# A change to a kernel

A Trainium2 kernel in raw Bass. Each change is traced through the code before it is run; then its result is given, and at the end why.

## The inputs

The reference program's inputs, by name, type and shape:

~~~text
x: float32 [3327, 256]
adj: int32 [3327, 3327]
L0_gnn_W_self: float32 [256, 256]
L0_gnn_b_self: float32 [256]
L0_gnn_W_nb: float32 [256, 256]
L0_gnn_b_nb: float32 [256]
L0_gnn_W_comb: float32 [512, 256]
L0_gnn_b_comb: float32 [256]
L0_ffn_W_q: float32 [256, 2048]
L0_ffn_keys: float32 [8, 128, 2, 128]
L0_ffn_down_embed: float32 [32768, 256]
L0_ffn_up_embed: float32 [32768, 256]
~~~

## The kernel

This version passes the check below. Parts that the changes do not touch are left out, as marked.

~~~python
from contextlib import ExitStack
import numpy as np
import concourse.bass as bass
from concourse import mybir
from concourse.alu_op_type import AluOpType as ALU
ACT = mybir.ActivationFunctionType
AX = mybir.AxisListType
F32, F16, BF16, I32 = mybir.dt.float32, mybir.dt.float16, mybir.dt.bfloat16, mybir.dt.int32
P = 128
D = 256
KD = D // P
HEADS, KEYS, TOPK = 8, 128, 16
EPS = 1e-5
TINY = 1e-30
UP = 2048.0
TAKEN = -(2.0 ** 127)
RECTS = [(0, 1, 16), (1, 1, 8), (2, 2, 5), (4, 4, 3), (8, 8, 1)]
SLOTS = [(i0 + a) * TOPK + b for i0, ni, nj in RECTS for a in range(ni) for b in range(nj)]
S = len(SLOTS)
assert all(i * TOPK + j in SLOTS for i in range(TOPK) for j in range(TOPK) if (i + 1) * (j + 1) <= TOPK)
def graph_and_experts(nc, x, adj_t, wself_t, wnb_t, wcomb, bcols, bcomb, wq_t, keys_t, down_t, up, out):
    N = x.shape[0]
    T = (N + P - 1) // P
    LAST = N - (T - 1) * P
    CA = 20
    PH = 2 * HEADS
    assert T % 2 == 0
    GROUPS = [(T * g // 4, T * (g + 1) // 4) for g in range(4)]
    with ExitStack() as ctx:
        def sb(name, shape, dt=F32):
            return ctx.enter_context(nc.sbuf_tensor(name, shape, dt))
        def psum(name, shape, dt=F32):
            return ctx.enter_context(nc.psum_tensor(name, shape, dt))
        def sem(name):
            return ctx.enter_context(nc.semaphore(name))
# ... lines 36 to 135 left out
        inv_ready, mask_act, mask_rest = sem("inv_ready"), sem("mask_act"), sem("mask_rest")
        agg_done, deg_step, rdeg_ready, aggn_ready = sem("agg_done"), sem("deg_step"), sem("rdeg_ready"), sem("aggn_ready")
        tp_done, lhs_ready, ob_done, r1_ready, x1_ready = (
            sem("tp_done"), sem("lhs_ready"), sem("ob_done"), sem("r1_ready"), sem("x1_ready"))
# ... lines 140 to 153 left out
        def wait_apart(eng, s, value, own):
            eng.wait_ge(s, value)
            eng.sem_inc(own, 1)
        def tiles_loop(eng, first, last, offsets, step):
            lo_i = 2 - min(offsets) + (-min(offsets)) % 2
            n2 = (T - 1 - max(offsets) - lo_i + 1) // 2
            for i in range(first, lo_i):
                step(i, i % 2, lambda off, i=i: 0 <= i + off < T)
            with eng.Fori(lo_i // 2, lo_i // 2 + n2) as pair:
                step(pair * 2, 0, lambda off: True)
                step(pair * 2 + 1, 1, lambda off: True)
            for i in range(lo_i + 2 * n2, last + 1):
                step(i, i % 2, lambda off, i=i: 0 <= i + off < T)
        def loads(t, b):
            return 8 * (t - b) + 16
        def at_least(eng, s, value):
            if type(value) is not int or value > 0:
                eng.wait_ge(s, value)
        block = ctx.enter_context(nc.Block())
        @block.sync
        def _(sp):
            def load_x(g):
                t0, t1 = GROUPS[g]
                if t1 < T:
                    sp.dma_start(xs[:, t0:t1, :],
                                 x[t0 * P:t1 * P, :].rearrange("(t p) d -> p t d", p=P)).then_inc(x_in[g], 16)
                    return
                sp.dma_start(xs[:, t0:T - 1, :],
                             x[t0 * P:(T - 1) * P, :].rearrange("(t p) d -> p t d", p=P)).then_inc(x_in[g], 16)
                sp.wait_ge(zeroed, 1)
                sp.dma_start(xs[0:LAST, T - 1, :], x[(T - 1) * P:N, :]).then_inc(x_in[g], 16)
            def load_small():
                sp.dma_start(wc_in, wcomb.rearrange("(c p) d -> p c d", p=P)).then_inc(small_in, 16)
                sp.dma_start(wn_in[:], wnb_t.rearrange("(c p) d -> p c d", p=P)).then_inc(small_in, 16)
                sp.dma_start(ws_in, wself_t.rearrange("(c p) d -> p c d", p=P)).then_inc(small_in, 16)
                sp.dma_start(b_in[:], bcols).then_inc(small_in, 16)
                sp.dma_start(bc_in[:], bcomb).then_inc(small_in, 16)
            def spread_bias():
                sp.wait_ge(cvec_ready, 6)
                sp.dma_start(cbias[:], cpart[:]).then_inc(bias_in, 16)
            def load_raw(t, b):
                at_least(sp, mask_act, t - 1)
                at_least(sp, mask_rest, t - 1)
                sp.dma_start(raw[:, b], adj_t[bass.ds(t, 1)].rearrange("o p c i -> (o p) c i")).then_inc(raw_loaded[b], 16)
            def load_cur(t, b):
                if type(t) is int and t == 0:
                    for ready in xs_ready:
                        sp.wait_ge(ready, 1)
                at_least(sp, tp_done, t - 1)
                at_least(sp, x1_ready, t - 1)
                sp.dma_start(xs_cur[:, b], xs[:, bass.ds(t, 1), :].rearrange("p o d -> p (o d)")).then_inc(xs_loaded[b], 16)
                rows = LAST if type(t) is int and t == T - 1 else P
                sp.dma_start(x_cur[0:rows, b], x[bass.ds(t * P, rows), :]).then_inc(x_loaded[b], 16)
            def store(t, b):
                sp.wait_ge(out_ready, t + 1)
                rows = LAST if type(t) is int and t == T - 1 else P
                sp.dma_start(out[bass.ds(t * P, rows), :], out_sb[0:rows, b]).then_inc(stored[b], 16)
            def step(i, b, live):
                if live(5):
                    load_raw(i + 5, 1 - b)
                if live(3) and not (type(i) is int and i == -3):
                    load_cur(i + 3, 1 - b)
                if live(-4):
                    store(i - 4, b)
            load_x(0)
            load_x(1)
            load_small()
            load_x(2)
            load_x(3)
            load_raw(0, 0)
            sp.dma_start(wq_in, wq_t).then_inc(fold_in, 16)
            sp.dma_start(keys_in, keys_t).then_inc(fold_in, 16)
            load_cur(0, 0)
            load_raw(1, 1)
            sp.dma_start(down_sb[:], down_t.rearrange("(c p) s -> p c s", p=P)).then_inc(expert_in, 16)
            sp.dma_start(up_sb[:], up).then_inc(expert_in, 16)
            spread_bias()
            tiles_loop(sp, -3, T + 3, (-4, 5), step)
            for b in range(2):
                sp.wait_ge(stored[b], 8 * T)
        @block.gpsimd
        def _(pool):
# ... lines 236 to 245 left out
            def rstd_of_x(g):
                r = slice(*GROUPS[g])
                pool.wait_ge(stats_x, GROUPS[g][1])
                pool.tensor_scalar(rs0[:, r], mv[:, r, 1], EPS, UP ** -2, ALU.add, ALU.mult).then_inc(rstd_x, 1)
                pool.wait_ge(rstd_x, 4 * g + 1)
                pool.tensor_tensor(rs1[:, r], rs0[:, r], neg_half[:, r], ALU.pow).then_inc(rstd_x, 1)
                pool.wait_ge(rstd_x, 4 * g + 2)
                pool.tensor_tensor(rs0[:, r], mv[:, r, 0], rs1[:, r], ALU.mult).then_inc(rstd_x, 1)
                pool.wait_ge(rstd_x, 4 * g + 3)
                pool.tensor_scalar(shift_x[:, r], rs0[:, r], -1.0, None, ALU.mult).then_inc(rstd_x, 1)
            def low_of_x(g):
                r = slice(*GROUPS[g])
                pool.wait_ge(hi_ready[g], 1)
                pool.tensor_tensor(lo[:, r], xs[:, r], hi[:, r, 0:D], ALU.subtract).then_inc(lo_ready[g], 1)
            def pairs(t, b):
                wait_apart(pool, ranked, 4 * t + 4, apart_pool)
                slot = 0
                for i0, ni, nj in RECTS:
                    o = cand[:, b, :, slot:slot + ni * nj].rearrange("p h (i j) -> p h i j", j=nj)
                    sx = s16[:, b, 0, :, i0:i0 + ni].rearrange("p h (i o) -> p h i o", o=1)
                    sy = s16[:, b, 1, :, 0:nj].rearrange("p h (o j) -> p h o j", o=1)
                    last = pool.tensor_tensor(o, sx.to_broadcast([P, HEADS, ni, nj]),
                                              sy.to_broadcast([P, HEADS, ni, nj]), ALU.add)
                    slot += ni * nj
                last.then_inc(cand_ready, 1)
            def fall(t, b):
                at_least(pool, e1_ready, t)
                wait_apart(pool, cand_ready, t + 1, apart_pool)
                pool.tensor_tensor(below[:], cand[:, b], cand[:, b, :, 0:1].to_broadcast([P, HEADS, S]),
                                   ALU.subtract).then_inc(below_ready, 1)
            def fall_top(t):
                at_least(pool, e16_ready, t)
                wait_apart(pool, top_ready, t + 1, apart_pool)
                pool.tensor_tensor(drop[:], top[:], top[:, :, 0:1].to_broadcast([P, HEADS, TOPK]),
                                   ALU.subtract).then_inc(drop_ready, 1)
            def weigh(t):
                def chain(n):
                    wait_apart(pool, pool_step, 5 * t + n, apart_pool)
                pool.wait_ge(e1_ready, t + 1)
                wait_apart(pool, taken_ready, t + 1, apart_pool)
                pool.tensor_tensor(sel[:], e1[:], taken[:], ALU.mult).then_inc(pool_step, 1)
                chain(1)
                wait_apart(pool, zrec_ready, t + 1, apart_pool)
                pool.tensor_tensor(prob[:], sel[:],
                                   zrec[:].rearrange("p (h o) -> p h o", o=1).to_broadcast([P, HEADS, S]),
                                   ALU.mult).then_inc(pool_step, 1)
            def sum_heads(t):
                def chain(n):
                    wait_apart(pool, pool_step, 5 * t + n, apart_pool)
                chain(2)
                pool.tensor_tensor(half4, prob[:, 0:4], prob[:, 4:8], ALU.add).then_inc(pool_step, 1)
                chain(3)
                pool.tensor_tensor(half2, half4[:, 0:2], half4[:, 2:4], ALU.add).then_inc(pool_step, 1)
                chain(4)
                pool.tensor_tensor(coef[:], half2[:, 0], half2[:, 1], ALU.add).then_inc(pool_step, 1)
                chain(5)
            def scale_by_gelu(t, b):
                at_least(pool, wt_done, t)
                wait_apart(pool, gelu_ready, t + 2 - b, apart_pool)
                pool.tensor_tensor(w[:], coef[:], gelu_all[:, bass.ds(t, 1), :].rearrange("p o s -> p (o s)"),
                                   ALU.mult).then_inc(w_ready, 1)
            def residual(t, b):
                wait_apart(pool, r1_ready, t + 1, apart_pool)
                wait_apart(pool, x_loaded[b], loads(t, b), apart_pool)
                pool.tensor_tensor(x1[:, bass.ds(t, 1), :].rearrange("p o d -> p (o d)"), r1[:], x_cur[:, b],
                                   ALU.add).then_inc(x1_ready, 1)
            def rstd_of(t):
                at_least(pool, x2_ready, t)
                wait_apart(pool, mv_ready, t + 1, apart_pool)
                pool.tensor_scalar(veps[:], mvb[:, 1:2], EPS, UP ** -2, ALU.add, ALU.mult).then_inc(veps_step, 1)
                wait_apart(pool, veps_step, 2 * t + 1, apart_pool)
                pool.tensor_tensor(rstd[:], veps[:], neg_half[:, 0:1], ALU.pow).then_inc(veps_step, 1)
                wait_apart(pool, veps_step, 2 * t + 2, apart_pool)
                pool.tensor_scalar(shift[:], mvb[:, 0:1], rstd[:], -1.0, ALU.mult, ALU.mult).then_inc(rstd_ready, 1)
            def low_of_x2t(t):
                pool.wait_ge(x2hi_ready, t + 1)
                wait_apart(pool, x2t_ready, t + 1, apart_pool)
                pool.tensor_tensor(x2t_lo[:], x2t[:], x2t_hi[:], ALU.subtract).then_inc(x2lo_ready, 1)
            def finish(t, b):
                if type(t) is not int or t > 1:
                    pool.wait_ge(stored[b], loads(t, b) - 16)
                wait_apart(pool, up_kept, t + 1, apart_pool)
                pool.tensor_tensor(out_sb[:, b], up_keep[:], x1[:, bass.ds(t, 1), :].rearrange("p o d -> p (o d)"),
                                   ALU.add).then_inc(out_ready, 1)
            def mask_part(t, b):
                wait_apart(pool, raw_loaded[b], loads(t, b), apart_pool)
                if type(t) is not int or t > 1:
                    wait_apart(pool, agg_done, t - 1, apart_pool)
                pool.tensor_scalar(mask[:, b, CA:T], raw[:, b, CA:T], 1.0, 0.0, ALU.min,
                                   ALU.max).then_inc(mask_rest, 1)
            def step(i, b, live):
                if live(-1) and not live(0):
                    pairs(i - 1, 1 - b)
                if live(-2):
                    fall_top(i - 2)
                if live(-1) and live(0):
                    pairs(i - 1, 1 - b)
                if live(1) and not (type(i) is int and i == -1):
                    low_of_x2t(i + 1)
                if live(-1):
                    fall(i - 1, 1 - b)
                if live(-2):
                    weigh(i - 2)
                if live(2):
                    residual(i + 2, b)
                if live(-2):
                    sum_heads(i - 2)
                if live(2):
                    rstd_of(i + 2)
                if live(-2):
                    scale_by_gelu(i - 2, b)
                if live(4):
                    mask_part(i + 4, b)
                if live(-3):
                    finish(i - 3, 1 - b)
            rstd_of_x(0)
            rstd_of_x(1)
            low_of_x(0)
            rstd_of_x(2)
            rstd_of_x(3)
            low_of_x(2)
            residual(0, 0)
            rstd_of(0)
            low_of_x2t(0)
            pool.wait_ge(mask_rest, 3)
            tiles_loop(pool, -1, T + 2, (-3, 4), step)
        @block.scalar
        def _(act):
            def keep_wab():
                act.wait_ge(folded, 1)
                act.copy(wab[:, 0:2], tp_ps[:].rearrange("p (a b) k -> p a (b k)", a=2)).then_inc(fold_kept, 1)
                act.wait_ge(folded, 2)
                act.copy(wab[:, 2:4], tp2_ps[:].rearrange("p (a d) -> p a d", a=2)).then_inc(fold_kept, 1)
            def keep_wsim(n):
                act.wait_ge(folded, 4 + n)
                act.copy(wsim[:, n % 2, (n // 2) * 512:(n // 2 + 1) * 512],
                         sim_ps[n % 2][:].rearrange("p a k -> p (a k)")).then_inc(fold_kept, 1)
            def high_of_wsim(g):
                if g == 0:
                    act.wait_ge(scale_step, 2)
                act.activation(wsim_hi[:, :, g * 512:(g + 1) * 512], wsim[:, :, g * 512:(g + 1) * 512], ACT.Copy,
                               scale=wsim_scale[:, 1:2]).then_inc(hi_split, 1)
            def normalise_x(g):
                t0, t1 = GROUPS[g]
                act.wait_ge(rstd_x, 4 * g + 4)
                for t in range(t0, t1):
                    last = act.activation(xs[:, t], xs[:, t], ACT.Identity, bias=shift_x[:, t:t + 1], scale=rs1[:, t:t + 1])
                last.then_inc(xs_ready[g], 1)
            def high_of_x(g):
                r = slice(*GROUPS[g])
                act.wait_ge(xs_ready[g], 1)
                act.copy(hi[:, r, 0:D], xs[:, r]).then_inc(hi_ready[g], 1)
            def mask_inv(t, b):
                act.wait_ge(raw_loaded[b], loads(t, b))
                at_least(act, mask_act, t)
                act.activation(inv[:], raw[:, b, 0:CA], ACT.Relu, bias=1.0, scale=-1.0).then_inc(inv_ready, 1)
            def mask_of(t, b):
                act.wait_ge(inv_ready, t - 2)
                at_least(act, agg_done, t - 1)
                act.activation(mask[:, b, 0:CA], inv[:], ACT.Relu, bias=1.0, scale=-1.0).then_inc(mask_act, 1)
            def mean(t, b):
                act.wait_ge(rdeg_ready, t + 1)
                act.activation(aggn[:], agg_ps[b][:, 0:D], ACT.Copy, scale=rdeg[:, b:b + 1]).then_inc(aggn_ready, 1)
            def keep_lhs(t):
                act.wait_ge(tp_done, t + 1)
                act.copy(lhs4[:], tp_ps[:]).then_inc(lhs_ready, 1)
            def relu(t):
                act.wait_ge(ob_done, t + 1)
                at_least(act, x1_ready, t)
                act.activation(r1[:], ob_ps, ACT.Relu, scale=1.0 / UP).then_inc(r1_ready, 1)
            def normalise(t):
                at_least(act, tp2_done, t)
                wait_apart(act, rstd_ready, t + 1, apart_act)
                act.activation(x2[:], x1[:, bass.ds(t, 1), :].rearrange("p o d -> p (o d)"), ACT.Identity,
                               bias=shift[:], scale=rstd[:]).then_inc(x2_ready, 1)
            def keep_x2t(t):
                act.wait_ge(tp2_done, t + 1)
                act.copy(x2t_hi[:].rearrange("p k n -> p (k n)"), tp2_ps[:, 0:D]).then_inc(x2hi_ready, 1)
                act.copy(x2t[:].rearrange("p k n -> p (k n)"), tp2_ps[:, 0:D]).then_inc(x2t_ready, 1)
            def keep_sim(t, b, g):
                act.wait_ge(sim_done, 4 * t + g + 1)
                at_least(act, ranked, 4 * t - 4)
                act.activation(sim_sb[:, b, 4 * g:4 * g + 4], sim_ps[g % 2][:], ACT.Copy,
                               scale=wsim_scale[:, 2:3]).then_inc(sim_ready, 1)
            def keep_h(t, b):
                if b == 0:
                    at_least(act, gelu_ready, t)
                act.wait_ge(h_done, t + 1)
                act.activation(hpair[:, b], h_ps, ACT.Copy, scale=1.0 / UP).then_inc(h_ready, 1)
            def gelu_two(t):
                wait_apart(act, h_ready, t + 2, apart_act)
                act.activation(gelu_all[:, bass.ds(t, 2), :], hpair[:], ACT.Gelu).then_inc(gelu_ready, 2)
            def exp(t):
                act.wait_ge(below_ready, t + 1)
                at_least(act, pool_step, 5 * t - 4)
                act.activation(e1[:], below[:], ACT.Exp).then_inc(e1_ready, 1)
            def exp_top(t):
                act.wait_ge(drop_ready, t + 1)
                at_least(act, z_step, t)
                act.activation(e16[:], drop[:], ACT.Exp).then_inc(e16_ready, 1)
            def mark(t):
                act.wait_ge(top_ready, t + 1)
                at_least(act, pool_step, 5 * t - 4)
                act.activation(taken[:], rem2[:], ACT.Relu, bias=minus_one[:], scale=2.0 / TAKEN).then_inc(taken_ready, 1)
            def keep_up(t):
                act.wait_ge(up_done, t + 1)
                at_least(act, out_ready, t)
                act.copy(up_keep[:], up_ps[:, 0:D]).then_inc(up_kept, 1)
            def keep_wt(t):
                act.wait_ge(wt_done, t + 1)
                act.copy(wt[:], wt_ps).then_inc(wt_ready, 1)
            def step(i, b, live):
                masking = live(4)
                early = type(i) is int and i < 1
                if early and i < 0:
                    for g in range(4):
                        keep_sim(i + 1, 1 - b, g)
                elif live(1):
                    keep_x2t(i + 1)
                if live(2):
                    keep_lhs(i + 2)
                if early and i == 0:
                    for g in range(4):
                        keep_sim(i + 1, 1 - b, g)
                if live(-2):
                    exp_top(i - 2)
                    exp(i - 2)
                    mark(i - 2)
                if live(-3):
                    keep_up(i - 3)
                if b and live(0):
                    gelu_two(i - 1)
                if masking:
                    mask_inv(i + 4, b)
                if live(1):
                    keep_h(i + 1, 1 - b)
                if live(2):
                    relu(i + 2)
                if masking:
                    mask_of(i + 4, b)
                if live(1) and not early:
                    keep_sim(i + 1, 1 - b, 0)
                if live(2):
                    normalise(i + 2)
                if live(1) and not early:
                    keep_sim(i + 1, 1 - b, 1)
                if live(3):
                    mean(i + 3, 1 - b)
                if live(1) and not early:
                    keep_sim(i + 1, 1 - b, 2)
                    keep_sim(i + 1, 1 - b, 3)
                if live(-2):
                    keep_wt(i - 2)
            high_of_x(0)
            normalise_x(1)
            high_of_x(1)
            keep_wab()
            high_of_x(2)
            normalise_x(3)
            high_of_x(3)
            mean(0, 0)
            keep_wsim(0)
            keep_wsim(1)
            keep_lhs(0)
            keep_wsim(2)
            keep_wsim(3)
            relu(0)
            for n in range(4, PH // 2):
                keep_wsim(n)
            normalise(0)
            keep_x2t(0)
            for g in range(4):
                high_of_wsim(g)
            mean(1, 1)
            tiles_loop(act, -1, T + 2, (-3, 4), step)
        @block.vector
        def _(dve):
            dve.memset(xs[:, T - 1, :], 0.0).then_inc(zeroed, 1)
            dve.memset(minus_one[:], -1.0).then_inc(zeroed, 1)
            def mask_whole(t, b):
                dve.wait_ge(raw_loaded[b], loads(t, b))
                if t > 1:
                    dve.wait_ge(agg_done, t - 1)
                dve.tensor_scalar(mask[:, b, 0:CA], raw[:, b, 0:CA], 1.0, 0.0, ALU.min, ALU.max).then_inc(mask_act, 1)
                dve.tensor_scalar(mask[:, b, CA:T], raw[:, b, CA:T], 1.0, 0.0, ALU.min, ALU.max).then_inc(mask_rest, 1)
            def stats_of_x(g):
                t0, t1 = GROUPS[g]
                dve.wait_ge(x_in[g], 32 if t1 == T else 16)
                for t in range(t0, t1):
                    dve.bn_stats(st6[:, t], xs[:, t]).then_inc(stat_steps, 1)
                for t in range(t0, t1):
                    dve.wait_ge(stat_steps, t + 1)
                    dve.bn_aggr(mv[:, t], st6[:, t]).then_inc(stats_x, 1)
            def normalise_x(g):
                t0, t1 = GROUPS[g]
                dve.wait_ge(rstd_x, 4 * g + 2)
                for t in range(t0, t1):
                    last = dve.tensor_scalar(xs[:, t], xs[:, t], mv[:, t, 0:1], rs1[:, t:t + 1], ALU.subtract, ALU.mult)
                last.then_inc(xs_ready[g], 1)
            def low_of_x(g):
                r = slice(*GROUPS[g])
                dve.wait_ge(hi_ready[g], 1)
                dve.tensor_tensor(lo[:, r], xs[:, r], hi[:, r, 0:D], ALU.subtract).then_inc(lo_ready[g], 1)
            stats_of_x(0)
            stats_of_x(1)
            normalise_x(0)
            stats_of_x(2)
            stats_of_x(3)
            normalise_x(2)
            mask_whole(0, 0)
            low_of_x(1)
            low_of_x(3)
            dve.wait_ge(folded, 3)
            dve.wait_ge(small_in, 80)
            dve.tensor_tensor(cvec[:, 0], up_ps[0:1, 0:D], bc_in, ALU.add).then_inc(cvec_ready, 1)
            for n in range(3):
                dve.wait_ge(cvec_ready, 2 * n + 1)
                dve.tensor_copy(cpart[:, n], cvec[:, n]).then_inc(cvec_ready, 1)
                if n < 2:
                    dve.wait_ge(cvec_ready, 2 * n + 2)
                    dve.tensor_tensor(cvec[:, n + 1], cvec[:, n], cpart[:, n], ALU.subtract).then_inc(cvec_ready, 1)
            def largest(n):
                dve.wait_ge(fold_kept, 3 + n)
                dve.tensor_reduce(max8[:, n:n + 1], wsim[:, n % 2, (n // 2) * 512:(n // 2 + 1) * 512], AX.X, ALU.max,
                                  apply_absolute_value=True).then_inc(max_step, 1)
            def scale_wsim():
                dve.wait_ge(max_step, 8)
                dve.tensor_reduce(max1[:], max8[:], AX.X, ALU.max).then_inc(max_step, 1)
                mask_whole(2, 0)
                dve.wait_ge(max_turned, 1)
                dve.tensor_reduce(max0[:], up_ps[0:1, 0:P], AX.X, ALU.max).then_inc(max_step, 1)
                dve.wait_ge(max_spread, 1)
                dve.tensor_scalar(wsim_scale[:, 0:1], up_ps[:, P:P + 1], TINY, 2.0 ** -15, ALU.max,
                                  ALU.mult).then_inc(scale_step, 1)
                dve.wait_ge(scale_step, 1)
                dve.reciprocal(wsim_scale[:, 1:2], wsim_scale[:, 0:1]).then_inc(scale_step, 1)
                dve.tensor_scalar(wsim_scale[:, 2:3], wsim_scale[:, 0:1], 1.0 / UP, None, ALU.mult).then_inc(scale_step, 1)
            def low_of_wsim(g):
                dve.wait_ge(scale_step, 3)
                dve.wait_ge(hi_split, g + 1)
                dve.scalar_tensor_tensor(out=wsim_lo[:, :, g * 512:(g + 1) * 512],
                                         in0=wsim[:, :, g * 512:(g + 1) * 512], scalar=wsim_scale[:, 1:2],
                                         in1=wsim_hi[:, :, g * 512:(g + 1) * 512], op0=ALU.mult,
                                         op1=ALU.subtract).then_inc(lo_split, 1)
            def count_neighbours(t, b):
                dve.wait_ge(agg_done, t + 1)
                dve.tensor_scalar(deg1[:, b:b + 1], agg_ps[b][:, D:D + 1], 1.0, None, ALU.max).then_inc(deg_step, 1)
            def one_over_count(t, b):
                dve.wait_ge(deg_step, t + 1)
                dve.reciprocal(rdeg[:, b:b + 1], deg1[:, b:b + 1]).then_inc(rdeg_ready, 1)
            count = [0, 0]
            def signal(ins, b):
                count[b] += 1
                ins.then_inc(steps[b], 1)
                return count[b]
            def rank(t, b, sb_, g, *others):
                others = list(others) + [None] * 3
                wait_apart(dve, sim_ready, 4 * t + g + 1, apart_dve)
                if type(t) is not int or t > 1:
                    wait_apart(dve, cand_ready, t - 1, apart_dve)
                rows = range(4 * g, 4 * g + 4)
                best = [s16[:, b, q // HEADS, q % HEADS] for q in rows]
                done = [signal(dve.max(best[k][:, 0:8], sim_sb[:, b, q]), sb_) for k, q in enumerate(rows)]
                if others[0]:
                    others[0]()
                for k, q in enumerate(rows):
                    dve.wait_ge(steps[sb_], done[k])
                    done[k] = signal(dve.match_replace(rest[:, k], best[k][:, 0:8], sim_sb[:, b, q], TAKEN), sb_)
                if others[1]:
                    others[1]()
                for k in range(4):
                    dve.wait_ge(steps[sb_], done[k])
                    last = dve.max(best[k][:, 8:16], rest[:, k])
                    if k < 3:
                        signal(last, sb_)
                last.then_inc(ranked, 1)
                if others[2]:
                    others[2]()
            def take(t, b, sb_, h0):
                hs = range(h0, h0 + 4)
                if h0 == 0:
                    wait_apart(dve, cand_ready, t + 1, apart_dve)
                    if type(t) is not int or t > 0:
                        wait_apart(dve, drop_ready, t, apart_dve)
                        wait_apart(dve, taken_ready, t, apart_dve)
                n = {h: signal(dve.max(top[:, h, 0:8], cand[:, b, h]), sb_) for h in hs}
                for h in hs:
                    dve.wait_ge(steps[sb_], n[h])
                    n[h] = signal(dve.match_replace(rem1[:, h], top[:, h, 0:8], cand[:, b, h], TAKEN), sb_)
                for h in hs:
                    dve.wait_ge(steps[sb_], n[h])
                    n[h] = signal(dve.max(top[:, h, 8:16], rem1[:, h]), sb_)
                for h in hs:
                    dve.wait_ge(steps[sb_], n[h])
                    last = dve.match_replace(rem2[:, h], top[:, h, 8:16], rem1[:, h], TAKEN)
                    if h < HEADS - 1:
                        signal(last, sb_)
                if h0 + 4 == HEADS:
                    last.then_inc(top_ready, 1)
            def sum_top(t):
                dve.wait_ge(e16_ready, t + 1)
                dve.tensor_reduce(zsum[:], e16[:], AX.X, ALU.add).then_inc(z_step, 1)
            def one_over_sum(t):
                at_least(dve, pool_step, 5 * t - 3)
                dve.wait_ge(z_step, t + 1)
                dve.reciprocal(zrec[:], zsum[:]).then_inc(zrec_ready, 1)
            def stats(t):
                wait_apart(dve, x1_ready, t + 1, apart_dve)
                dve.bn_stats(st6b[:], x1[:, bass.ds(t, 1), :].rearrange("p o d -> p (o d)")).then_inc(st_step, 1)
            def mean_and_variance(t):
                wait_apart(dve, st_step, t + 1, apart_dve)
                dve.bn_aggr(mvb[:], st6b[:]).then_inc(mv_ready, 1)
            def step(i, b, live):
                if count[1 - b]:
                    dve.wait_ge(steps[1 - b], count[1 - b])
                    dve.sem_clear(steps[1 - b])
                count[1 - b] = 0
                count[b] = 0
                others = [None] * 6
                if live(-2):
                    others[0:2] = [lambda: sum_top(i - 2), lambda: one_over_sum(i - 2)]
                if live(2):
                    others[2:4] = [lambda: stats(i + 2), lambda: mean_and_variance(i + 2)]
                if live(3):
                    others[4:6] = [lambda: count_neighbours(i + 3, 1 - b), lambda: one_over_count(i + 3, 1 - b)]
                head = type(i) is int and i < 2
                r, rb = (i + 1, 1 - b) if head else (i, b)
                if (live(0) or head) and not (head and i == 1):
                    rank(r, rb, b, 0)
                    rank(r, rb, b, 1, others[0], others[1])
                    rank(r, rb, b, 2, None, others[2], others[3])
                    rank(r, rb, b, 3, others[4], others[5])
                else:
                    for other in others:
                        if other:
                            other()
                if live(-1):
                    take(i - 1, 1 - b, b, 0)
                    take(i - 1, 1 - b, b, 4)
            count_neighbours(0, 0)
            one_over_count(0, 0)
            for n in range(4):
                largest(n)
            mask_whole(1, 1)
            largest(4)
            stats(0)
            mean_and_variance(0)
            for n in range(5, PH // 2):
                largest(n)
            scale_wsim()
            for g in range(4):
                low_of_wsim(g)
            count_neighbours(1, 1)
            one_over_count(1, 1)
            tiles_loop(dve, -1, T + 1, (-2, 3), step)
        @block.tensor
        def _(pe):
            pe.wait_ge(small_in, 80)
            for dst, src, c0 in ((tp_ps[:].rearrange("p (a b) k -> p a (b k)", a=2), wn_in, 2),
                                 (tp2_ps[:].rearrange("p (a d) -> p a d", a=2), ws_in, 0)):
                for m in range(KD):
                    for k in range(KD):
                        mm = pe.matmul(dst[:, m], src[:, k, m * P:(m + 1) * P], wc_in[:, c0 + k], start=(k == 0),
                                       stop=(k == KD - 1))
                mm.then_inc(folded, 1)
            for c in range(4):
                mm = pe.matmul(up_ps[0:1, 0:D], b_in[:, c:c + 1], wc_in[:, c], start=(c == 0), stop=(c == 3))
            mm.then_inc(folded, 1)
            def fold_sim(n):
                if n == 0:
                    pe.wait_ge(fold_in, 32)
                if n > 1:
                    pe.wait_ge(fold_kept, n + 1)
                for a in range(4):
                    q = 4 * (n // 2) + a
                    mm = pe.matmul(sim_ps[n % 2][:, a], wq_in[:, q, (n % 2) * P:(n % 2 + 1) * P], keys_in[:, q],
                                   start=True, stop=True)
                mm.then_inc(folded, 1)
            def aggregate(t, b, c0, c1):
                if c0 == 0:
                    pe.wait_ge(mask_act, t + 1)
                    pe.wait_ge(mask_rest, t + 1)
                    at_least(pe, aggn_ready, t - 1)
                for c in range(c0, c1):
                    if type(t) is int and t == 0:
                        for g in range(len(GROUPS)):
                            if c == GROUPS[g][0]:
                                pe.wait_ge(hi_ready[g], 1)
                                pe.wait_ge(lo_ready[g], 1)
                    if c > 0:
                        pe.matmul(agg_ps[b][:, 0:D], mask[:, b, c], lo[:, c], start=False, stop=False)
                    mm = pe.matmul(agg_ps[b][:, 0:D + 1], mask[:, b, c], hi[:, c, 0:D + 1], start=(c == 0),
                                   stop=(c == T - 1))
                    if c == 0:
                        pe.matmul(agg_ps[b][:, 0:D], mask[:, b, c], lo[:, c], start=False, stop=False)
                return mm
            def turn(t, b):
                pe.wait_ge(aggn_ready, t + 1)
                pe.wait_ge(xs_loaded[b], loads(t, b))
                at_least(pe, lhs_ready, t)
                for k in range(KD):
                    pe.transpose(tp_ps[:, k], aggn[:, k * P:(k + 1) * P], ident[:])
                for k in range(KD):
                    mm = pe.transpose(tp_ps[:, KD + k], xs_cur[:, b, k * P:(k + 1) * P], ident[:])
                mm.then_inc(tp_done, 1)
            def combine(t):
                pe.wait_ge(lhs_ready, t + 1)
                at_least(pe, r1_ready, t)
                pe.matmul(ob_ps, up_rows[:], cbias[:], start=True, stop=False)
                for q in range(4):
                    mm = pe.matmul(ob_ps, lhs4[:, q], wab[:, q], start=False, stop=(q == 3))
                mm.then_inc(ob_done, 1)
            def turn_x2(t):
                pe.wait_ge(x2_ready, t + 1)
                at_least(pe, h_ready, t)
                for k in range(KD):
                    mm = pe.transpose(tp2_ps[:, k * P:(k + 1) * P], x2[:, k * P:(k + 1) * P], ident[:])
                mm.then_inc(tp2_done, 1)
            def similar(t):
                wait_apart(pe, x2lo_ready, t + 1, apart_pe)
                for g in range(4):
                    if type(t) is int and t == 0:
                        pe.wait_ge(lo_split, g + 1)
                    at_least(pe, sim_ready, 4 * t + g - 1)
                    for k in range(KD):
                        for lhs, rhs in ((x2t_hi, wsim_hi), (x2t_hi, wsim_lo), (x2t_lo, wsim_hi)):
                            mm = pe.matmul(sim_ps[g % 2][:].rearrange("p a k -> p (a k)"), lhs[:, k],
                                           rhs[:, k, g * 512:(g + 1) * 512], start=(k == 0 and rhs is wsim_hi and lhs is x2t_hi),
                                           stop=(k == KD - 1 and lhs is x2t_lo))
                    mm.then_inc(sim_done, 1)
            def descend(t):
                pe.wait_ge(x2t_ready, t + 1)
                for k in range(KD):
                    mm = pe.matmul(h_ps, x2t[:, k], down_sb[:, k], start=(k == 0), stop=(k == KD - 1))
                mm.then_inc(h_done, 1)
            def turn_w(t):
                at_least(pe, up_kept, t)
                wait_apart(pe, w_ready, t + 1, apart_pe)
                pe.transpose(wt_ps, w[:], ident[:]).then_inc(wt_done, 1)
            def ascend(t):
                pe.wait_ge(wt_ready, t + 1)
                pe.matmul(up_ps[:, 0:D], wt[:], up_sb[:], start=True, stop=True).then_inc(up_done, 1)
            def step(i, b, live):
                early = type(i) is int and i < 1
                if live(1) and not (early and i < 0):
                    turn_x2(i + 1)
                if early and i < 0:
                    similar(i + 1)
                if live(2):
                    turn(i + 2, b)
                if early and i == 0:
                    similar(i + 1)
                if live(-3):
                    ascend(i - 3)
                if live(3):
                    aggregate(i + 3, 1 - b, 0, 13)
                if live(1):
                    descend(i + 1)
                if live(2):
                    combine(i + 2)
                if live(3):
                    aggregate(i + 3, 1 - b, 13, T).then_inc(agg_done, 1)
                if live(1) and not early:
                    similar(i + 1)
                if live(-2):
                    turn_w(i - 2)
            pe.wait_ge(ident_ready, 1)
            aggregate(0, 0, 0, T).then_inc(agg_done, 1)
            fold_sim(0)
            fold_sim(1)
            turn(0, 0)
            fold_sim(2)
            fold_sim(3)
            pe.wait_ge(bias_in, 16)
            combine(0)
            for n in range(4, 8):
                fold_sim(n)
            aggregate(1, 1, 0, 9)
            pe.wait_ge(max_step, 9)
            pe.matmul(up_ps[0:1, 0:P], max1[:], ident[:], start=True, stop=True).then_inc(max_turned, 1)
            aggregate(1, 1, 9, 14)
            pe.wait_ge(max_step, 10)
            pe.matmul(up_ps[:, P:P + 1], ones_row, max0[:], start=True, stop=True).then_inc(max_spread, 1)
            turn_x2(0)
            aggregate(1, 1, 14, T).then_inc(agg_done, 1)
            pe.wait_ge(expert_in, 32)
            tiles_loop(pe, -1, T + 2, (-3, 3), step)
def kernel(x, adj, L0_gnn_W_self, L0_gnn_b_self, L0_gnn_W_nb, L0_gnn_b_nb, L0_gnn_W_comb, L0_gnn_b_comb,
           L0_ffn_W_q, L0_ffn_keys, L0_ffn_down_embed, L0_ffn_up_embed):
    import numpy as _np
    import concourse.bacc as _bacc
    from concourse import mybir as _mybir
    from concourse.bass_utils import run_bass_kernel_spmd as _run
    x, adj = _np.asarray(x), _np.asarray(adj)
    n = x.shape[0]
    tiles = -(-n // P)
    square = _np.zeros((tiles * P, tiles * P), adj.dtype)
    square[:n, :n] = adj
    adj_t = square.reshape(tiles, P, tiles, P).transpose(0, 3, 2, 1)
    wq_t = _np.asarray(L0_ffn_W_q).T.reshape(2 * HEADS, P, D).transpose(1, 0, 2)
    keys_t = _np.asarray(L0_ffn_keys).transpose(3, 2, 0, 1).reshape(P, 2 * HEADS, KEYS)
    b_self, b_nb = _np.asarray(L0_gnn_b_self), _np.asarray(L0_gnn_b_nb)
    bcols = _np.concatenate([b_self, b_nb]).reshape(4, P).T
    given = {
        "x": x,
        "adj_t": adj_t,
        "wself_t": _np.asarray(L0_gnn_W_self).T,
        "wnb_t": _np.asarray(L0_gnn_W_nb).T,
        "wcomb": _np.asarray(L0_gnn_W_comb),
        "bcols": bcols,
        "bcomb": _np.asarray(L0_gnn_b_comb).reshape(1, D),
        "wq_t": wq_t,
        "keys_t": keys_t,
        "down_t": _np.asarray(L0_ffn_down_embed)[SLOTS].T,
        "up": _np.asarray(L0_ffn_up_embed)[SLOTS],
    }
    nc = _bacc.Bacc("TRN2", target_bir_lowering=False, num_devices=1)
    arrays, args = {}, []
    for name, a in given.items():
        a = _np.ascontiguousarray(a)
        arrays[f"in_{name}"] = a
        args.append(nc.dram_tensor(f"in_{name}", a.shape, _mybir.dt.from_np(a.dtype), kind="ExternalInput").ap())
    out = nc.dram_tensor("out_x", (n, D), _mybir.dt.float32, kind="ExternalOutput").ap()
    graph_and_experts(nc, *args, out)
    r = _run(nc, [arrays], core_ids=[0])
    return r.results[0]["out_x"]
~~~

## The check

Each version is built for the chip and then run in the instruction-level simulator with its race detector on. The run must end, and the outputs must be finite and agree with the reference within bounds. A version can fail by a data race, a semaphore race, a deadlock, NaN or inf, wrong values, a read of memory that it has not written, or a refusal by the build. The simulator fills memory that was never written with NaN and refuses most reads of bytes that still belong to an earlier tile.

## Change 1, to the kernel above

~~~diff
--- before.py
+++ after.py
@@ -346,6 +346,9 @@
                     fall(i - 1, 1 - b)
                 if live(-2):
                     weigh(i - 2)
+                head = type(i) is int and i < 2
+                if head:
+                    mask_part(i + 4, b)
                 if live(2):
                     residual(i + 2, b)
                 if live(-2):
@@ -354,7 +357,7 @@
                     rstd_of(i + 2)
                 if live(-2):
                     scale_by_gelu(i - 2, b)
-                if live(4):
+                if live(4) and not head:
                     mask_part(i + 4, b)
                 if live(-3):
                     finish(i - 3, 1 - b)
@@ -456,17 +459,33 @@
                 act.copy(wt[:], wt_ps).then_inc(wt_ready, 1)
             def step(i, b, live):
                 masking = live(4)
-                early = type(i) is int and i < 1
-                if early and i < 0:
-                    for g in range(4):
-                        keep_sim(i + 1, 1 - b, g)
-                elif live(1):
+                head = type(i) is int and i < 2
+                if head:
+                    if i < 0:
+                        keep_sim(0, 0, 0)
+                    else:
+                        keep_x2t(i + 1)
+                    keep_lhs(i + 2)
+                    if i < 0:
+                        keep_sim(0, 0, 1)
+                    relu(i + 2)
+                    if i >= 0:
+                        keep_sim(i + 1, 1 - b, 0)
+                        keep_sim(i + 1, 1 - b, 1)
+                    keep_sim(i + 1, 1 - b, 2)
+                    keep_sim(i + 1, 1 - b, 3)
+                    if i == 1:
+                        gelu_two(0)
+                    keep_h(i + 1, 1 - b)
+                    normalise(i + 2)
+                    mask_inv(i + 4, b)
+                    mask_of(i + 4, b)
+                    mean(i + 3, 1 - b)
+                    return
+                if live(1):
                     keep_x2t(i + 1)
                 if live(2):
                     keep_lhs(i + 2)
-                if early and i == 0:
-                    for g in range(4):
-                        keep_sim(i + 1, 1 - b, g)
                 if live(-2):
                     exp_top(i - 2)
                     exp(i - 2)
@@ -483,15 +502,15 @@
                     relu(i + 2)
                 if masking:
                     mask_of(i + 4, b)
-                if live(1) and not early:
+                if live(1):
                     keep_sim(i + 1, 1 - b, 0)
                 if live(2):
                     normalise(i + 2)
-                if live(1) and not early:
+                if live(1):
                     keep_sim(i + 1, 1 - b, 1)
                 if live(3):
                     mean(i + 3, 1 - b)
-                if live(1) and not early:
+                if live(1):
                     keep_sim(i + 1, 1 - b, 2)
                     keep_sim(i + 1, 1 - b, 3)
                 if live(-2):
@@ -516,7 +535,8 @@
             keep_x2t(0)
             for g in range(4):
                 high_of_wsim(g)
-            mean(1, 1)
+                if g == 1:
+                    mean(1, 1)
             tiles_loop(act, -1, T + 2, (-3, 4), step)
         @block.vector
         def _(dve):
@@ -668,17 +688,33 @@
                     others[2:4] = [lambda: stats(i + 2), lambda: mean_and_variance(i + 2)]
                 if live(3):
                     others[4:6] = [lambda: count_neighbours(i + 3, 1 - b), lambda: one_over_count(i + 3, 1 - b)]
-                head = type(i) is int and i < 2
-                r, rb = (i + 1, 1 - b) if head else (i, b)
-                if (live(0) or head) and not (head and i == 1):
-                    rank(r, rb, b, 0)
-                    rank(r, rb, b, 1, others[0], others[1])
-                    rank(r, rb, b, 2, None, others[2], others[3])
-                    rank(r, rb, b, 3, others[4], others[5])
+                if live(0) and not (type(i) is int and i < 2):
+                    rank(i, b, b, 0)
+                    rank(i, b, b, 1, others[0], others[1])
+                    rank(i, b, b, 2, None, others[2], others[3])
+                    rank(i, b, b, 3, others[4], others[5])
+                elif type(i) is int and i < 2:
+                    if i < 0:
+                        rank(0, 0, b, 0)
+                    others[2]()
+                    others[3]()
+                    if i < 1:
+                        for g in range(1 if i < 0 else 0, 4):
+                            rank(i + 1, 1 - b, b, g)
+                    else:
+                        take(0, 0, b, 0)
+                        take(0, 0, b, 4)
+                    others[4]()
+                    others[5]()
+                    return
                 else:
+                    if live(-1):
+                        take(i - 1, 1 - b, b, 0)
+                        take(i - 1, 1 - b, b, 4)
                     for other in others:
                         if other:
                             other()
+                    return
                 if live(-1):
                     take(i - 1, 1 - b, b, 0)
                     take(i - 1, 1 - b, b, 4)
@@ -695,8 +731,9 @@
             scale_wsim()
             for g in range(4):
                 low_of_wsim(g)
-            count_neighbours(1, 1)
-            one_over_count(1, 1)
+                if g == 0:
+                    count_neighbours(1, 1)
+                    one_over_count(1, 1)
             tiles_loop(dve, -1, T + 1, (-2, 3), step)
         @block.tensor
         def _(pe):
@@ -761,9 +798,9 @@
                 for k in range(KD):
                     mm = pe.transpose(tp2_ps[:, k * P:(k + 1) * P], x2[:, k * P:(k + 1) * P], ident[:])
                 mm.then_inc(tp2_done, 1)
-            def similar(t):
+            def similar(t, gs=range(4)):
                 wait_apart(pe, x2lo_ready, t + 1, apart_pe)
-                for g in range(4):
+                for g in gs:
                     if type(t) is int and t == 0:
                         pe.wait_ge(lo_split, g + 1)
                     at_least(pe, sim_ready, 4 * t + g - 1)
@@ -786,15 +823,25 @@
                 pe.wait_ge(wt_ready, t + 1)
                 pe.matmul(up_ps[:, 0:D], wt[:], up_sb[:], start=True, stop=True).then_inc(up_done, 1)
             def step(i, b, live):
-                early = type(i) is int and i < 1
-                if live(1) and not (early and i < 0):
+                if type(i) is int and i < 2:
+                    if i < 0:
+                        similar(0, (0,))
+                        turn(1, 1)
+                        similar(0, (1,))
+                        combine(1)
+                        similar(0, (2, 3))
+                    else:
+                        turn_x2(i + 1)
+                        turn(i + 2, b)
+                        combine(i + 2)
+                        similar(i + 1)
+                    descend(i + 1)
+                    aggregate(i + 3, 1 - b, 0, T).then_inc(agg_done, 1)
+                    return
+                if live(1):
                     turn_x2(i + 1)
-                if early and i < 0:
-                    similar(i + 1)
                 if live(2):
                     turn(i + 2, b)
-                if early and i == 0:
-                    similar(i + 1)
                 if live(-3):
                     ascend(i - 3)
                 if live(3):
@@ -805,7 +852,7 @@
                     combine(i + 2)
                 if live(3):
                     aggregate(i + 3, 1 - b, 13, T).then_inc(agg_done, 1)
-                if live(1) and not early:
+                if live(1):
                     similar(i + 1)
                 if live(-2):
                     turn_w(i - 2)
~~~

### Trace

**Step 1. Hunks in order.**
- Pool `step`: for integer i < 2, `mask_part(i + 4, b)` moves ahead of `residual` (mask, raw, mask_rest, agg_done).
- ACT `step`: for i = -1, 0, 1 a new fixed order followed by `return`. `early` disappears (lhs4, r1, sim_sb, hpair, x2, inv, mask, aggn).
- ACT preamble: `mean(1, 1)` runs after `high_of_wsim(1)`.
- DVE `step`: new head branch. In the tail branch `take` goes before `others`, then returns.
- DVE preamble: `count_neighbours(1, 1)` and `one_over_count(1, 1)` follow `low_of_wsim(0)`.
- PE: `similar(t, gs)`. The head interleaves similar, turn and combine, then descend and one whole `aggregate`.
- The buffer and PSUM declarations are left out, so the placement of views such as h_ps, ob_ps and wt_ps is unseen.

**Step 2. Loop bounds and names.** `lo_i` is 6 for Pool, ACT and PE, and 4 for DVE. Trips -1, 0, 1 are therefore always integers. Inside `Fori` i is not an int, so `live(0) and not (...)` is true. No `early` remains on ACT or PE. The DVE `head` is gone with its uses. CA = 20 implies T > 20, so live(2), live(3) and live(4) hold in the head and `others[2]` to `others[5]` are callable.

**Step 3. Preamble: can the moved mean and count block each other?** ACT runs high(0), high(1), then `act.wait_ge(rdeg_ready, 2)`. DVE runs low(0), needing hi_split 1, then waits for agg_done 2. PE reaches that through max_step 9 and 10, both earlier on DVE, and `turn_x2(0)`, which needs x2_ready 1 from `normalise(0)`, earlier on ACT. No cycle. DVE low(1) needs hi_split 2, issued before the mean. `mean(1)` overwrites aggn after `keep_lhs(0)` waited for tp_done 1, so `turn(0)` has finished reading.

**Step 4. Trip -1 (b = 1).**
- PE: sim g0 (x2lo_ready 1, lo_split 1); `turn(1,1)` (aggn_ready 2, xs_loaded[1] 16, lhs_ready 1); sim g1, with no sim_ready wait; `combine(1)` (lhs_ready 2, r1_ready 1); sim g2, g3 (sim_ready 1, 2); descend(0); aggregate(2,0) (mask counts 3, aggn_ready 1).
- ACT: keep_sim 0, keep_lhs(1) (tp_done 2), keep_sim 1, relu(1) (ob_done 2, x1_ready 1), keep_sim 2 and 3, keep_h(0,0), normalise(1).

The producers appear in matching order. sim_ps[0] is rewritten by g2 only after sim_ready 1, and sim_ps[1] by g3 after 2. Each group waits for its own `lo_split, g + 1`.

**Step 5. Pool and DVE in trip -1.** `mask_part(3,1)` needs raw_loaded[1] = 8·2+16 = 32 and agg_done 2. SP issues that load after the mask counts reach 2, and aggregate(1,1) is in the PE preamble. Then `residual(1)` needs r1_ready 2. DVE does rank g0 (sim_ready 1), stats(1) (x1_ready 2), then g1 to g3, then count(2) (agg_done 3). None of ACT's keep_sim calls needs DVE here, since ranked 4·0-4 is skipped. normalise(1) needs rstd_ready 2, through mv_ready 2. ACT then runs mask_inv(3), mask_of(3) (inv_ready 1, agg_done 2) and mean(2) (rdeg_ready 3). This trip drains.

**Step 6. Trip 0 (b = 0): does the early mask starve anyone?** Pool runs `low_of_x2t(1)` first (x2hi_ready 2), so PE `similar(1)` has x2lo_ready 2. mask_part(4,0) needs raw_loaded[0] 48; SP needs mask counts 3 for that load. It also needs agg_done 3, from trip -1 on PE, which does not need residual(2).
PE order is turn_x2(1) (x2_ready 2, h_ready 1), turn(2), combine(2), similar(1), descend(1), aggregate(3). ACT has keep_x2t(1), keep_lhs(2), relu(2), keep_sim ×4, keep_h(1,1). `relu(2)` wants x1_ready 2, already met. DVE stats(2) needs x1_ready 3 from residual(2), which follows relu(2). `mean(3)` wants rdeg_ready 4; DVE reaches it after sim_ready 8 and agg_done 4.

**Step 7. Trip 1 (b = 1).** Pool does pairs(0) (ranked 4), low_of_x2t(2), fall(0), mask_part(5,1) (raw_loaded[1] 48, agg_done 4), residual(3). SP loads raw(5) after mask counts 4, which trip -1 produced.
ACT stores sim tile 2 in slot 0 after `ranked` 4, when every rank of tile 0 is complete. `gelu_two(0)` waits h_ready 2, and keep_h(2,0) waits gelu_ready 2, produced just before it. PE `similar(2)` needs sim_ready up to 10, supplied by keep_sim(2,·,0) and (2,·,1) before that gelu. DVE does stats(3), take(0) (cand_ready 1), then count(4), agg_done 5. No wait points back to a later call.

**Step 8. Reused buffers.** Could ACT overwrite x2t_hi under `similar`? keep_x2t(t+1) waits tp2_done, and PE issues turn_x2(t+1) after similar(t) and descend(t). The Trainium skill's TensorE page says matmuls complete in program order. The same argument covers lhs4: turn(t+1), and so tp_done, follows combine(t). h_ps is rewritten by descend(1) only after `at_least(pe, h_ready, t)` in turn_x2(1). agg_ps[1] is rewritten by aggregate(3), which waits aggn_ready 2, and aggn_ready 2 follows DVE's count through rdeg_ready.
For mvb, stats(2) waits x1_ready 3, and residual(2) comes after rstd_of(1) on Pool. Every core's share of the earlier read precedes its share of residual(2), so all-core completion covers it. For inv, `at_least(act, mask_act, t)` closes the rewrite.

**Step 9. Does rank lose an ordering without its callbacks?** Each match_replace and second max waits `steps[sb_], done[k]`. rest[:, 3] is last read by an unsignalled max, but the next group's first maxes come later on a FIFO queue and their counts are waited before the replace. The callbacks supplied none of this. At step start `steps[1 - b]` is awaited at its full count and cleared. The early returns leave `count[b]` correct: trip 1's take counts on steps[1], cleared at i = 2.

**Step 10. Tail, i = T.** take(T-1) now precedes sum_top(T-2). It needs cand_ready T, drop_ready T-1 and taken_ready T-1. Pool issues pairs(T-1) first (ranked 4T), then fall_top(T-2) (e16_ready T-2, top_ready T-1, both from trip T-1). ACT exp_top(T-2) needs z_step T-2, from sum_top(T-3). exp and mark need pool_step 5(T-2)-4 = 5(T-3)+1, the first step of weigh(T-3), which needs zrec_ready T-2, also from trip T-1. None needs sum_top(T-2). top and rem2 stay guarded by drop_ready and taken_ready. At T+1, live(-1) is false and sum_top(T-1) runs.

**Step 11. Shared increments and banks.** mask_act is raised by DVE three times and then by ACT, with mask_inv(3) waiting for 3. mask_rest is ordered by `pool.wait_ge(mask_rest, 3)`. The extra `similar(0, …)` calls only raise apart_pe, and no printed line waits on it. Bank sharing cannot be read. The printed waits tie h_ps to tp2_ps, and that pairing stays ordered in the head, while up_ps and wt_ps are not touched there.

**Step 12. Handover and weighing.** At i = 2, PE aggregate(5) needs mask counts 6 and aggn_ready 4, both met by trips 0 and 1. similar(3) needs sim_ready 11 upwards, and rank(2) has 12 available. Each tile index is still produced once, in ascending order. The riskiest new access is the split `similar(0, …)` around turn and combine against ACT's reads of sim_ps, closed by `at_least(pe, sim_ready, 4 * t + g - 1)` and the matching keep_sim order. No fault was found, so a pass is the forecast. The residual doubt is the unseen PSUM layout.

Verdict before the run: it passes the check (chance of passing: 89 in 100).

### Result

The version passed the check.

## Why change 1 passed

A near version deadlocked:

~~~text
DeadlockException: Deadlock detected!
simulate(): machine quiescent with 15 timeline(s) still parked — deadlock:
  Core 0: ACT waits for an instruction of its own.
  The program has branches, so an instruction said to be still to come may never run.
  Core 0: ACT is stuck at I-1355 (EventSemaphore, just before kernel.py:437): gelu_ready (Sem168) is 0 and must be >= 2. ACT I-1363 (Activation, kernel.py:440) would add 2, but
~~~

From that version to this one:

~~~diff
--- before.py
+++ after.py
@@ -475,8 +475,8 @@
                     keep_sim(i + 1, 1 - b, 2)
                     keep_sim(i + 1, 1 - b, 3)
+                    if i == 1:
+                        gelu_two(0)
                     keep_h(i + 1, 1 - b)
                     normalise(i + 2)
-                    if i == 1:
-                        gelu_two(0)
                     mask_inv(i + 4, b)
                     mask_of(i + 4, b)
@@ -709,7 +709,11 @@
                     return
                 else:
+                    if live(-1):
+                        take(i - 1, 1 - b, b, 0)
+                        take(i - 1, 1 - b, b, 4)
                     for other in others:
                         if other:
                             other()
+                    return
                 if live(-1):
                     take(i - 1, 1 - b, b, 0)
~~~

The place that could most easily break is the ACT order in trip 1. The new head branch returns before the ordinary `if b and live(0)` call of `gelu_two(i - 1)`, so it must place that call itself.

`keep_h(2, 0)` has b = 0 and runs `at_least(act, gelu_ready, t)`, a wait for 2. The only increment of `gelu_ready` that can meet it is the 2 from `gelu_two(0)`, on the same engine. ACT is a strict FIFO queue (a skill page), so the producer must be issued first. Here it is: `if i == 1:` / `gelu_two(0)` stands before `keep_h(i + 1, 1 - b)`. Its own wait, `h_ready` at 2, is met by `keep_h(0, 0)` in trip -1 and `keep_h(1, 1)` in trip 0.

The near version called `keep_h` and `normalise(i + 2)` first and `gelu_two(0)` after them. Its message names the pair: ACT stuck at I-1355 with `gelu_ready` 0 and needing 2, while ACT I-1363, still to come, "would add 2". In the kernel before the change, the ordinary step protected this, with `gelu_two(i - 1)` ahead of `keep_h(i + 1, 1 - b)`.

The wait guards a reuse: it keeps `hpair[:, 0]` from being overwritten before the gelu has read it.

The trace in hindsight. The forecast was right. Step 7 decided it: "keep_h(2,0) waits gelu_ready 2, produced just before it", with `h_ready` 2 already available. That is the pair the near version's message names, although step 12 ranked the split `similar(0, …)` as the riskiest access instead. One clause of step 10 is wrong as worded: the first step of `weigh(T-3)` is the `sel` multiply, which waits for `e1_ready` and `taken_ready`. Only the second, the `prob` multiply, waits for `zrec_ready` T-2. The conclusion stands, since neither needs sum_top(T-2). Recounted values hold, among them `raw_loaded[1]` 32 and 48, `sim_ready` up to 10 for `similar(2)`, and 5(T-2)-4 = 5(T-3)+1 in step 10. Steps 1, 11 and 12 left bank placement open because the PSUM declarations are left out; the pass settles it for the simulator's check, not for the chip, where nothing was run.

To carry over. When a prologue branch with an early return replaces an ordinary step, list every call the return skips. Check on each in-order engine that a call raising a semaphore is placed before the call on that engine that waits for it, as `gelu_two(0)` before `keep_h(2, 0)`.
